# A change to a kernel

A Trainium2 kernel in raw Bass. Each change is traced through the code before it is run; then its result is given, and at the end why.

## The inputs

From the reference program:

~~~python
kernel_name = 'mk_gnn_resnorm_d4_gnn_r8_03eb74'
~~~

The reference program's inputs, by name, type and shape:

~~~text
x: float32 [1250, 1024]
src: int32 [21250]
dst: int32 [21250]
edge_type_8: int32 [21250]
L0_gnn_W: float32 [1024, 1024]
L0_gnn_b: float32 [1024]
L1_gnn_W_self0: float32 [1024, 1024]
L1_gnn_W_neigh0: float32 [1024, 1024]
L1_gnn_b0: float32 [1024]
L1_gnn_W_self1: float32 [1024, 1024]
L1_gnn_W_neigh1: float32 [1024, 1024]
L1_gnn_b1: float32 [1024]
L2_gnn_rms_w: float32 [1024]
L2_gnn_W_down: float32 [1024, 256]
L2_gnn_Wl: float32 [256, 256]
L2_gnn_Wr: float32 [256, 256]
L2_gnn_att: float32 [4, 64]
L2_gnn_W_up: float32 [256, 1024]
L3_gnn_weight: float32 [8, 1024, 1024]
L3_gnn_root: float32 [1024, 1024]
L3_gnn_bias: float32 [1024]
L3_gnn_w_gate: float32 [2048, 1024]
L3_gnn_b_gate: float32 [1024]
~~~

## The kernel

This version passes the check below. Parts that the changes do not touch are left out, as marked.

~~~python
from contextlib import ExitStack
import concourse.bass as bass
from concourse import mybir
F32 = mybir.dt.float32
F32R = mybir.dt.float32r
F16 = mybir.dt.float16
I32 = mybir.dt.int32
ALU = mybir.AluOpType
ACT = mybir.ActivationFunctionType
AX = mybir.AxisListType
N = 1250
D = 1024
NT = 10
EP = 125
ET = 170
NREL = 8
ROWS = [128] * 9 + [98]
HW = [640, 610]
HC = [[(0, 384), (384, 256)], [(0, 384), (384, 226)]]
CH = [(0, 418), (418, 416), (834, 416)]
TPAD = 1280
RPAD = 10240
LN_EPS = 1e-5
RMS_EPS = 1e-6
NEG = -3.0e38
XS = 1024.0
KB = 1024
BASE = 16512
class Sem:
    def __init__(self, h):
        self.h = h
        self.n = 0
class Queue:
    def __init__(self):
        self.items = []
        self.seen = {}
    def wait(self, tok):
        sem, v = tok
        if v > self.seen.get(sem, 0):
            self.seen[sem] = v
            self.items.append(lambda e: e.wait_ge(sem.h, v))
    def put(self, fn, deps, sem, k):
        last = {}
        for s, v in deps:
            last[s] = max(v, last.get(s, 0))
        for t in last.items():
            self.wait(t)
        if sem is None:
            self.items.append(fn)
            return None
        sem.n += k
        self.items.append(lambda e: fn(e).then_inc(sem.h, k))
        return (sem, sem.n)
    def run(self, e):
        for f in self.items:
            f(e)
def program(nc, x, xt, src, dst, ety, w0, b0, ws0, wn0, bb0, ws1, wn1, bb1, rmsw, wdown, wl, wr, att, wup, wupt,
            wrel, root, bias, wgate, bgate, out):
    ctx = ExitStack()
    with ctx:
        def sem(name):
            return Sem(ctx.enter_context(nc.semaphore(name)))
        def at(name, shape, dt, kb):
            return nc.alloc_sbuf_tensor_at(name, shape, dt, offset=BASE + int(kb * KB))
        def dram(name, shape, dt=F32):
            return nc.dram_tensor(name, shape, dt, kind="Internal").ap()
        T0 = [dram(f"T0_{i}", (TPAD, N)) for i in range(3)]
        TR = dram("TR", (RPAD, N))
        EM = dram("EM", (TPAD, N * 4))
        X1 = dram("X1", (N, D))
        X2 = dram("X2", (N, D))
        HD = dram("HD", (N, D))
        ZD = dram("ZD", (N, D))
        BD = dram("BD", (N, N))
        XW = dram("XW", (2, 8, 128, N))
        WW = dram("WW", (2, 8, 128, 2, 2, 128))
        GD = dram("GD", (128, 2, N))
        XL = dram("XL", (N, 256))
        XR = dram("XR", (N, 256))
        PE, DV, AC, PL, SP = Queue(), Queue(), Queue(), Queue(), Queue()
        P, V, A, G = sem("P"), sem("V"), sem("A"), sem("G")
        dmas = []
        def dsem(name):
            s = sem(name)
            dmas.append(s)
            return s
        def pe(fn, *deps):
            return PE.put(fn, deps, P, 1)
        def dv(fn, *deps, chain=True):
            if chain:
                DV.wait((V, V.n))
            return DV.put(fn, deps, V, 1)
        def ac(fn, *deps):
            return AC.put(fn, deps, A, 1)
        def pl(fn, *deps):
            return PL.put(fn, deps, G, 1)
        def dma(q, s, o, i, *deps, scattered=False):
            return q.put(lambda e: e.dma_start(o, i, allow_slow_non_contiguous=scattered), deps, s, 16)
        def barrier(also=()):
            for q in (PE, DV, AC, SP):
                for s in (P, V, A, *bar_dmas, *also):
                    q.wait((s, s.n))
        banks = [ctx.enter_context(nc.psum_tensor(f"ps{i}", [128, 512], F32)) for i in range(8)]
        free = [[] for _ in range(8)]
        turn = [0]
        def bank(n=8):
            b = turn[0] % n
            turn[0] += 1
            return b, banks[b]
        def mm(b, ap, pairs, *deps):
            for t in (*free[b], *deps):
                PE.wait(t)
            n = len(pairs)
            for q, (l, r, *t) in enumerate(pairs):
                for tok in t:
                    PE.wait(tok)
                f = (lambda e, l=l, r=r, q=q: e.matmul(ap, l, r, start=(q == 0), stop=(q == n - 1)))
                tok = PE.put(f, (), P if q == n - 1 else None, 1)
            return tok
# ... lines 120 to 135 left out
        rw = at("rw", [128, 8], F32, 17.625)
# ... lines 137 to 142 left out
        rms = at("rms", [128, 10], F32, 18.15625)
        t10 = at("t10", [128, 10], F32, 18.21875)
        mvb = at("mvb", [128, NT, 2], F32, 18.28125)
        rsd = at("rsd", [128, NT], F32, 18.375)
        vpe = at("vpe", [128, NT], F32, 18.4375)
        nmr = at("nmr", [128, NT], F32, 18.5)
        stb = at("stb", [128, NT, 4, 6], F32, 18.5625)
        O = 19.5
# ... lines 151 to 162 left out
        def fill(s, table, value, r0, r1, *deps):
            n = (r1 - r0) // 128 * (table.shape[1] // 250)
            return dma(SP, s, table[r0:r1, :].rearrange("(p a) (b f) -> p (a b) f", p=128, f=250),
                       value[:, None, :].broadcast_to([128, n, 250]), *deps)
# ... lines 167 to 173 left out
        def pace():
            return paced[-2:-1] or [g_zero]
# ... lines 176 to 235 left out
        def scatter(s, table, w, t, bound, *deps):
            flat = table.rearrange("a b -> (a b)").rearrange("(c d) -> c d", d=1)
            return PL.put(lambda e: e.indirect_dma_start(
                out=flat, out_offset=bass.IndirectOffsetOnAxis(ap=adr[:, w, t:t + 1], axis=0),
                in_=cnt[:, w, t:t + 1], in_offset=None, bounds_check=bound, oob_is_err=True, compute_op=ALU.add),
                deps, s, 16)
# ... lines 242 to 251 left out
        def project(n):
            i, j = n // 2, n % 2
            r, c = ROWS[i], slice(512 * j, 512 * j + 512)
            b, ps = bank(5)
            tok = mm(b, ps[0:r, :], [(xin[:, k, 128 * i:128 * i + r], wt[:, k, c]) for k in range(8)], *t_w0)
            free[b] = [dv(lambda e: e.tensor_tensor(yraw[0:r, i, c], ps[0:r, :], bc[0:r, c], ALU.add), tok, t_b, chain=False)]
# ... lines 258 to 311 left out
        dv(lambda e: e.tensor_copy(deg[0:98, 9:10], dgp[0:98, 0, 9:10]))
        def rsqrt(y, v, t, deps=()):
            s = ac(lambda e: e.activation(y, v, ACT.Sqrt), (V, V.n), *deps)
            dv(lambda e: e.reciprocal(y, y), s)
            dv(lambda e: e.tensor_tensor(t, v, y, ALU.mult))
            dv(lambda e: e.tensor_tensor(t, t, y, ALU.mult))
            dv(lambda e: e.tensor_scalar(out=t, in0=t, scalar1=-0.5, scalar2=1.5, op0=ALU.mult, op1=ALU.add))
            return dv(lambda e: e.tensor_tensor(y, y, t, ALU.mult))
        def stats(i, j, v, deps):
            return dv(lambda e: e.bn_stats(stb[0:ROWS[i], i, j, :], v), *deps, chain=False)
        def aggregate(i, n):
            r = ROWS[i]
            return dv(lambda e: e.bn_aggr(mvb[0:r, i, :], stb[0:r, i, 0:n, :].rearrange("p a b -> p (a b)")))
        def rstd(i0, i1):
            dv(lambda e: e.tensor_scalar(out=vpe[:, i0:i1], in0=mvb[:, i0:i1, 1], scalar1=LN_EPS, scalar2=None, op0=ALU.add))
            rsqrt(rsd[:, i0:i1], vpe[:, i0:i1], nmr[:, i0:i1])
            return dv(lambda e: e.scalar_tensor_tensor(out=nmr[:, i0:i1], in0=mvb[:, i0:i1, 0], scalar=-1.0,
                                                       in1=rsd[:, i0:i1], op0=ALU.mult, op1=ALU.mult))
# ... lines 330 to 348 left out
        NX = 4
        s_xr = [dsem(f"s_xr{i}") for i in range(NX)]
        s_xo = [dsem(f"s_xo{i}") for i in range(NX)]
        def transpose_rows(i, tile, deps, split):
            r = ROWS[i]
            for h in range(2):
                b, ps = bank()
                for t in (*free[b], *deps):
                    PE.wait(t)
                for m in range(4):
                    k = 4 * h + m
                    f = (lambda e, k=k, m=m, ps=ps: e.transpose(
                        ps[:, 128 * m:128 * m + r], tile[0:r, 128 * k:128 * k + 128], ident[0:r, 0:r]))
                    tok = PE.put(f, (), P if m == 3 else None, 1)
                pv = ps[:, :].rearrange("p (m c) -> p m c", m=4)[:, :, 0:r]
                s = (slice(None), slice(4 * h, 4 * h + 4), slice(128 * i, 128 * i + r))
                if split:
                    t = ac(lambda e, pv=pv, s=s: e.activation(xth[s], pv, ACT.Copy), tok)
                    free[b] = [dv(lambda e, pv=pv, s=s: e.tensor_tensor(xtl[s], pv, xth[s].bitcast(F32), ALU.subtract),
                                  t, chain=False)]
                else:
                    free[b] = [ac(lambda e, pv=pv, s=s: e.activation(xT[s], pv, ACT.Copy), tok)]
            return tok
        def turn_counts(d):
            r = ROWS[d]
            for g in range(3):
# ... lines 375 to 378 left out
                for m, k in enumerate(ks):
                    f = (lambda e, m=m, k=k, ps=ps: e.transpose(
                        ps[0:ROWS[k], 128 * m:128 * m + r], bp[0:r, d, 128 * k:128 * k + ROWS[k]].bitcast(F32),
                        ident[0:r, 0:r]))
                    tok = PE.put(f, (), P if k == ks[-1] else None, 1)
                for k0, n, rk in ((4 * g, 4, 128),) if g < 2 else ((8, 1, 128), (9, 1, 98)):
                    pv = ps[0:rk, :].rearrange("p (m c) -> p m c", m=4)[:, k0 - 4 * g:k0 - 4 * g + n, 0:r]
                    o = am[0:rk, k0:k0 + n, 128 * d:128 * d + r]
                    if g == 1:
                        t = dv(lambda e, pv=pv, o=o: e.tensor_copy(o, pv), tok, chain=False)
                    else:
                        t = ac(lambda e, pv=pv, o=o: e.activation(o, pv, ACT.Copy), tok)
                    if k0 <= d < k0 + n:
                        blk = am[0:r, d, 128 * d:128 * d + r]
                        dv(lambda e: e.tensor_tensor(blk, blk.bitcast(F32), ident[0:r, 0:r], ALU.subtract), t, chain=False)
                free[b] = [t]
            return tok
        used = [[t_bp] for _ in range(NX)]
        t_n = {}
        def fill_counts(n):
            for c in filled:
                t = fill(s_z1, TR, zero, 640 * c, 640 * c + 640)
                n -= 1
                if n == 0:
                    break
            return t
        filled = iter(range(16))
        def load_x(i):
            r, a = ROWS[i], i % NX
            t_xr[i] = dma(SP, s_xr[a], zt[a][0:r, :], x[128 * i:128 * i + r, :], *used[a])
# ... lines 409 to 411 left out
        def turn_x1(i):
            used[i % NX].append(transpose_rows(i, zt[i % NX], [t_n[i]], i >= 8))
        for i in range(NT):
            r, a = ROWS[i], i % NX
            for j in range(2):
                b, ps = bank()
                c = slice(512 * j, 512 * j + 512)
                tok = mm(b, ps[0:r, :], [(bp[0:ROWS[k], k, 128 * i:128 * i + r], y[0:ROWS[k], k, c])
                                         for k in range(NT) for y in (yhi, ylo)], t_y[9])
                free[b] = [dv(lambda e, i=i, r=r, a=a, c=c, ps=ps: e.scalar_tensor_tensor(
                    out=zt[a][0:r, c], in0=ps[0:r, :], scalar=dis[0:r, i:i + 1], in1=zt[a][0:r, c],
                    op0=ALU.mult, op1=ALU.add), tok, t_xr[i], chain=False)]
                stats(i, j, zt[a][0:r, c], free[b])
            aggregate(i, 2)
            t_rs = rstd(i, i + 1)
            t_n[i] = ac(lambda e, i=i, r=r, a=a: e.activation(
                zt[a][0:r, :], zt[a][0:r, :], ACT.Identity, scale=rsd[0:r, i:i + 1], bias=nmr[0:r, i:i + 1]), t_rs)
            used[a] = [dma(AC, s_xo[a], X1[128 * i:128 * i + r, :], zt[a][0:r, :], t_n[i])]
            if i > 0:
                turn_x1(i - 1)
                if i + 3 < NT:
                    load_x(i + 3)
            t_z1 = [fill_counts(1)]
        t_bp_read = {}
        turn_x1(9)
        for d in (8, 9, 2, 3, 4, 5, 6, 7, 0, 1):
            t_bp_read[d] = turn_counts(d)
        t_x1 = (P, P.n)
        hhi = at("hhi", [128, NT, 256], F32R, O + 127.5)
        hlo = at("hlo", [128, NT, 256], F32R, O + 137.5)
        wb = [at(f"wb{i}", [128, 2, 8, 256], F32R, O + 147.5 + 16 * i) for i in range(2)]
        wp = [at(f"wp{i}", [128, 8, 128], F32, O + 179.5 + 4 * i) for i in range(2)]
        s_wp = [dsem(f"s_wp{i}") for i in range(2)]
        s_ho = [dsem(f"s_ho{i}") for i in range(5)]
        s_tx = [dsem(f"s_tx{i}") for i in range(5)]
        wp_used = [[t_bp_read[9], t_bd], [t_bp_read[9], t_bd]]
        wb_used = [[t_bp_read[5], t_bd], [t_bp_read[7], t_bd]]
        tt_used = [[] for _ in range(5)]
        wturn, tturn = [0], [0]
        def load_w(w, q, n):
            for m in range(2):
                a = wturn[0] % 2
                wturn[0] += 1
                t0 = dma(SP, s_wp[a], wp[a][:, :, :], w[2 * q + m], *wp_used[a])
                c = slice(128 * m, 128 * m + 128)
                t1 = ac(lambda e, a=a, c=c: e.activation(wb[n][:, 0, :, c], wp[a][:, :, :], ACT.Copy), t0, *wb_used[n])
                t2 = dv(lambda e, a=a, c=c: e.tensor_tensor(wb[n][:, 1, :, c], wp[a][:, :, :],
                                                            wb[n][:, 0, :, c].bitcast(F32), ALU.subtract), t1, chain=False)
                wp_used[a] = [t2]
            return t2
        def three(i, n):
            s = slice(128 * i, 128 * i + ROWS[i])
            return [p for k in range(8) for p in ((xth[:, k, s], wb[n][:, 0, k, :]), (xth[:, k, s], wb[n][:, 1, k, :]),
                                                  (xtl[:, k, s], wb[n][:, 0, k, :]))]
        def sage(ws, wn, t_n, ready, finish):
            t_xi = {0: ready(0)}
            for q in range(4):
                for i in range(NT):
                    r = ROWS[i]
                    if q == 0 and i + 1 < NT:
                        t_xi[i + 1] = ready(i + 1)
                    b, ps = bank()
                    tok = mm(b, ps[0:r, 0:256], three(i, 0), *t_n, *t_xi[i])
                    t1 = ac(lambda e, i=i, r=r, ps=ps: e.activation(hhi[0:r, i, :], ps[0:r, 0:256], ACT.Copy), tok)
                    t_h = dv(lambda e, i=i, r=r, ps=ps: e.tensor_tensor(
                        hlo[0:r, i, :], ps[0:r, 0:256], hhi[0:r, i, :].bitcast(F32), ALU.subtract), t1, chain=False)
                    free[b] = [t_h]
                    if q == 0 and i == 8:
                        t_s = [load_w(ws, 0, 1)]
                wb_used[0] = [tok]
                for i in range(NT):
# ... lines 483 to 486 left out
                                                   for k in range(NT) for h in (hhi, hlo)], t_h, (A, t_am_a), (V, t_am_v))
                    wb_used[1] = [tok]
                    free[b] = [finish(q, i, r, ps, tok)]
                    if i == 3 and q < 3:
                        t_n = [load_w(wn, q + 1, 0)]
                if q < 3:
                    t_s = [load_w(ws, q + 1, 1)]
        def load_bias(v, *deps):
            return dma(SP, s_bc, bc[:, :], v.rearrange("(a n) -> a n", a=1).broadcast_to([128, D]), *deps)
        t_am_a, t_am_v = A.n, V.n
        first = [load_w(wn0, 0, 0)]
        stores = [(s, s.n) for s in s_xo]
        for q in (DV, AC, SP):
            for t in (*stores, t_bd):
                q.wait(t)
        t_b = load_bias(bb0, t_x1)
        s_em = dsem("s_em")
        def split_x1(i):
            if i in (2, 4, 6):
                t_z1.append(fill_counts(2))
            if i >= 8:
                return [(A, t_am_a), (V, t_am_v)]
            s = (slice(None), slice(None), slice(128 * i, 128 * i + 128))
            t = ac(lambda e: e.activation(xth[s], xT[s], ACT.Copy))
            return [dv(lambda e: e.tensor_tensor(xtl[s], xT[s], xth[s].bitcast(F32), ALU.subtract), t, chain=False)]
        t_hd = {}
        def finish_inner(q, i, r, ps, tok):
            a = tturn[0] % 5
            tturn[0] += 1
            cq = slice(256 * q, 256 * q + 256)
            if q > 0 and i in (1, 4, 7):
                c = 3 * q - 3 + i // 3
                fill(s_em, EM, neg, 128 * c, 128 * c + 128, g_neg)
            t = dv(lambda e: e.tensor_tensor(tt[a][0:r, :], ps[0:r, 0:256], bc[0:r, cq], ALU.add),
                   tok, t_b, *tt_used[a], chain=False)
            last = dv(lambda e: e.scalar_tensor_tensor(
                out=tt[a][0:r, :], in0=ps[0:r, 256:512], scalar=dinv[0:r, i:i + 1], in1=tt[a][0:r, :],
                op0=ALU.mult, op1=ALU.add), t, chain=False)
            t = ac(lambda e: e.activation(tt[a][0:r, :], tt[a][0:r, :], ACT.Relu), last)
            t_st = dma(AC, s_ho[a], HD[128 * i:128 * i + r, cq], tt[a][0:r, :], t)
            t_hd.setdefault(i, []).append(t_st)
            tt_used[a] = [t_st]
            return last
        sage(ws0, wn0, first, split_x1, finish_inner)
        s_tr = dsem("s_tr")
        for t in range(ET):
            scatter(s_tr, TR, 1, t, RPAD * N - 1, t_z1[-1], (s_tr, s_tr.n), t_adr[1, t])
        t_tr = (s_tr, s_tr.n)
        t_em = fill(s_em, EM, neg, 1152, 1280)
        NL = 4
# ... lines 537 to 540 left out
        def load_h(i):
            r, a = ROWS[i], i % NL
            t_lt[i] = dma(SP, s_lt[a], lt[a][0:r, :], HD[128 * i:128 * i + r, :], *lt_used[a], *t_hd[i])
# ... lines 544 to 547 left out
        def turn_h(i):
            lt_used[i % NL] = wb_used[1] = [transpose_rows(i, lt[i % NL], [t_lt[i]], True)]
            if i + NL < NT:
                load_h(i + NL)
            return [(A, A.n), (V, V.n)]
        zl = [at(f"zl{i}", [128, D], F32, kb) for i, kb in enumerate(
            (11.75, O + 147.5, O + 151.5, O + 155.5, O + 159.5, O + 179.5, O + 183.5))]
        NZ = len(zl)
# ... lines 556 to 559 left out
        def finish_outer(q, i, r, ps, tok):
            cq = slice(256 * q, 256 * q + 256)
            if q == 3 and i == 0:
                slots = [*tt_used[0], *tt_used[1], *tt_used[2], *tt_used[3]], *[wb_used[0]] * 4, *[wp_used[0] + wp_used[1]] * 2
                for m in range(NZ):
                    rm = ROWS[m]
                    dma(SP, s_zl[m], zl[m][0:rm, 0:768], ZD[128 * m:128 * m + rm, 0:768], *slots[m], *z_rows[m])
                    t_zl[m] = dma(SP, s_zl[m], zl[m][0:rm, 768:1024], X1[128 * m:128 * m + rm, 768:1024])
            kept = q == 3 and i < NZ
            if kept:
                o, t_x = zl[i][0:r, 768:1024], t_zl[i]
            else:
                a = tturn[0] % 5 if q < 3 else i - NZ + 2
                tturn[0] += 1
                o = (tt[a] if q < 3 else t3[i - NZ])[0:r, :]
                t_x = dma(SP, s_tx[a], o, X1[128 * i:128 * i + r, cq], *tt_used[a], *((t_em,) if q == 3 else ()))
            t = dv(lambda e: e.tensor_tensor(o, o, bc[0:r, cq], ALU.add), t_x, t_b, chain=False)
            t = dv(lambda e: e.tensor_tensor(o, o, ps[0:r, 0:256], ALU.add), tok, t, chain=False)
# ... lines 578 to 580 left out
            if not kept:
                z_rows.setdefault(i, []).append(dma(AC, s_ho[a], ZD[128 * i:128 * i + r, cq], o, last))
                tt_used[a] = [z_rows[i][-1], t]
            if q == 3:
# ... lines 585 to 589 left out
        def norm_x2(i, t):
            r, a = ROWS[i], i % NZ
            t_x2[i] = ac(lambda e: e.activation(zl[a][0:r, :], zl[a][0:r, :], ACT.Identity, scale=rsd[0:r, i:i + 1],
                                                bias=nmr[0:r, i:i + 1]), t_rs[i], *t)
            t_st[i] = dma(AC, s_x2[a], X2[128 * i:128 * i + r, :], zl[a][0:r, :], t_x2[i])
        t_rs, t_st = {}, {}
        wd = at("wd", [128, 8, 256], F32, O + 127.5)
        wlr = at("wlr", [128, 2, 2, 256], F32, O + 135.5)
        xd = at("xd", [128, 2, N], F32, O + 94.5)
        wds = at("wds", [128, 2, 8, 256], F32R, O + 78.5)
        xlx = at("xlx", [128, NT, 4, 65], F32, O + 150)
        xrn = at("xrn", [128, NT, 256], F32, O + 160.25)
        atb = at("atb", [128, 256], F32, O + 171)
        zg = at("zg", [128, NT, 256], F32, O + 104.5)
        zh = at("zh", [128, NT, 256], F32, O + 114.5)
        ed = at("ed", [128, NT, 4], F32, O + 187.5)
        s_wd = dsem("s_wd")
        sage(ws1, wn1, first, turn_h, finish_outer)
        t_l1 = (P, P.n)
        dma(SP, s_wd, rw[:, :], rmsw.rearrange("(k p) -> p k", p=128), scattered=True)
        dma(SP, s_wd, wd[:, :, :], wdown.rearrange("(k p) n -> p k n", p=128), t_l1)
        dma(SP, s_wd, wlr[:, 0, :, :], wl.rearrange("(k p) n -> p k n", p=128))
        dma(SP, s_wd, wlr[:, 1, :, :], wr.rearrange("(k p) n -> p k n", p=128))
        t_wd = dma(SP, s_wd, atb[:, :],
                   att.rearrange("h d -> (h d)").rearrange("(a n) -> a n", a=1).broadcast_to([128, 256]), t_l1)
        dv(lambda e: e.tensor_tensor(t10[:, :], rsd[:, :], rsd[:, :], ALU.mult))
        dv(lambda e: e.tensor_tensor(t10[:, :], t10[:, :], mvb[:, :, 1], ALU.mult))
        dv(lambda e: e.tensor_scalar(out=vpe[:, :], in0=t10[:, :], scalar1=RMS_EPS, scalar2=None, op0=ALU.add))
        t_rms = rsqrt(rms[:, :], vpe[:, :], t10[:, :])
        t = dv(lambda e: e.tensor_tensor(wd[:, :, :], wd[:, :, :], rw[:, :, None].broadcast_to([128, 8, 256]), ALU.mult), t_wd)
        t = ac(lambda e: e.activation(wds[:, 0, :, :], wd[:, :, :], ACT.Copy), t)
        t_wd2 = dv(lambda e: e.tensor_tensor(wds[:, 1, :, :], wd[:, :, :], wds[:, 0, :, :].bitcast(F32), ALU.subtract), t)
        for i in range(NT):
            t_p = transpose_rows(i, zl[i % NZ], [t_x2[i]], True)
            n = i + NZ
            if n < NT:
                r, a = ROWS[n], n % NZ
                t = dma(SP, s_zl[a], zl[a][0:r, :], ZD[128 * n:128 * n + r, :], t_p, t_st[i], *z_rows[n])
                norm_x2(n, (t,))
            if i in (3, 6, 9):
                c0, cn = CH[i // 3 - 1]
                t_xt = (V, V.n)
                for o in range(2):
                    b, ps = bank()
                    oo = slice(128 * o, 128 * o + 128)
                    tok = mm(b, ps[:, 0:cn], [p for k in range(8) for p in (
                        (wds[:, 0, k, oo], xth[:, k, c0:c0 + cn]), (wds[:, 0, k, oo], xtl[:, k, c0:c0 + cn]),
                        (wds[:, 1, k, oo], xth[:, k, c0:c0 + cn]))], t_wd2, t_xt)
                    free[b] = [ac(lambda e, o=o, c0=c0, cn=cn, ps=ps: e.activation(
                        xd[:, o, c0:c0 + cn], ps[:, 0:cn], ACT.Copy), tok)]
        t_xd = (A, A.n)
        t_kept = [t_st[i] for i in range(NT)]
        t_on = dv(lambda e: e.memset(xlx[:, :, :, 64:65], 1.0), t_p, *t_kept)
        s_xl = dsem("s_xl")
        for i in range(NT):
            r = ROWS[i]
            b, ps = bank()
            for w in range(2):
                tok = mm(b, ps[0:r, 256 * w:256 * w + 256],
                         [(xd[:, k, 128 * i:128 * i + r], wlr[:, w, k, :]) for k in range(2)], t_xd, t_wd)
            dv(lambda e, i=i, r=r, ps=ps: e.tensor_scalar(
                out=xlx[0:r, i, :, 0:64], in0=ps[0:r, 0:256].rearrange("p (h d) -> p h d", h=4), scalar1=rms[0:r, i:i + 1],
                scalar2=None, op0=ALU.mult), tok, chain=False)
            t0 = dv(lambda e, i=i, r=r, ps=ps: e.tensor_scalar(
                out=xrn[0:r, i, :], in0=ps[0:r, 256:512], scalar1=rms[0:r, i:i + 1], scalar2=None, op0=ALU.mult),
                chain=False)
            free[b] = [t0]
            dma(AC, s_xl, XL[128 * i:128 * i + r, :].rearrange("p (h d) -> p h d", h=4), xlx[0:r, i, :, 0:64], t0)
            t_xl = dma(AC, s_xl, XR[128 * i:128 * i + r, :], xrn[0:r, i, :], t0)
        def logits(z, tmp, tgt, m, xa, xb, *deps):
            pr = z.shape[0]
            dv(lambda e: e.tensor_tensor(z, xa, xb, ALU.add), *deps, chain=False)
            dv(lambda e: e.scalar_tensor_tensor(out=tmp.rearrange("p m f -> p (m f)"), in0=z.rearrange("p m f -> p (m f)"),
                                                scalar=0.2, in1=z.rearrange("p m f -> p (m f)"), op0=ALU.mult,
                                                op1=ALU.max))
            dv(lambda e: e.tensor_tensor(z, tmp, atb[0:pr, None, :].broadcast_to([pr, m, 256]), ALU.mult))
            return dv(lambda e: e.tensor_reduce(out=tgt, in_=z.rearrange("p m (h d) -> p (m h) d", h=4), axis=AX.X,
                                                op=ALU.add))
        for i0, i1, r in ((0, 9, 128), (9, 10, 98)):
            t_ed = diag_logits(dv, zg, zh, ed, atb, xlx, xrn, i0, i1, r, t_wd)
        s_ed = dsem("s_ed")
        diag = EM.rearrange("a (b h) -> (a b) h", h=4)
# ... lines 672 to 675 left out
        def weights(tiles, raw, parts, sems, raw_used, parts_used):
            t_raw, t_hi, t_w = {}, {}, {}
            def load(n):
                if n < len(tiles):
                    t_raw[n] = dma(SP, sems[n % 3], raw[n % 3][:, :, :], tiles[n], *raw_used[n % 3])
            def hi(n):
                if n < len(tiles):
                    t_hi[n] = ac(lambda e: e.activation(parts[n % 3][:, 0, :, :], raw[n % 3][:, :, :], ACT.Copy),
                                 t_raw[n], *parts_used[n % 3])
            def lo(n):
                if n < len(tiles):
                    t_w[n] = dv(lambda e: e.tensor_tensor(parts[n % 3][:, 1, :, :], raw[n % 3][:, :, :],
                                                          parts[n % 3][:, 0, :, :].bitcast(F32), ALU.subtract),
                                t_hi[n], chain=False)
                    raw_used[n % 3] = [t_w[n]]
# ... lines 691 to 711 left out
        def meanwhile():
# ... lines 713 to 730 left out
            for n in range(16):
# ... lines 732 to 753 left out
                for g in range(2):
                    f = (lambda e, g=g, ps=ps: e.transpose(
                        ps[:, 128 * g:128 * g + 128], wa_t[:, 128 * g:128 * g + 128], ident[:, :]))
                    tok = PE.put(f, (), P if g else None, 1)
                wa_used = [tok]
                whl_used2[n % 3][:] = [tok]
                a = n % 2
                pv = ps[:, 0:256].rearrange("p (g c) -> p g c", g=2)
                t = ac(lambda e, pv=pv, a=a: e.activation(wb_t[a][:, 0, :, :], pv, ACT.Copy), tok, *wb_used[a])
                t = dv(lambda e, pv=pv, a=a: e.tensor_tensor(wb_t[a][:, 1, :, :], pv, wb_t[a][:, 0, :, :].bitcast(F32),
                                                             ALU.subtract), t, *wb_used[a], chain=False)
                free[b] = [t]
                wb_used[a] = [dma(AC, s_ww[a], WW[n // 8, n % 8], wb_t[a][:, :, :, :].bitcast(F32), t)]
                lo2(n + 2)
                yield
        NB = 5
# ... lines 770 to 776 left out
        LAG = 8
        def put_logits(t):
            PL.put(lambda e: e.indirect_dma_start(
                out=diag, out_offset=bass.IndirectOffsetOnAxis(ap=adr[:, 0, t:t + 1], axis=0),
                in_=ee[:, t, :], in_offset=None, bounds_check=TPAD * N - 1, oob_is_err=True),
                (t_ee[t], t_dg, (s_sc, s_sc.n)), s_sc, 16)
# ... lines 783 to 807 left out
        pb = [at(f"pb{i}", [128, N], F32, O + 40 + 4.90625 * i) for i in range(6)]
        NPT = 11
        pt = [at(f"pt{i}", [128, 4, 128], F32, O + 128 + 2 * i) for i in range(NPT)]
        gn = at("gn", [128, NT, 256], F32, O + 160.25)
        gT = at("gT", [128, 2, N], F32, O + 170.25)
        wu = at("wu", [128, 2, D], F32, O + 180.25)
        mx = at("mx", [128, 2, 4], F32, O + 69.5)
        rd = at("rd", [128, 2, 4], F32, O + 69.5625)
        s_eb = [dsem(f"s_eb{i}") for i in range(2)]
        t_exp, t_eb, eb_used, t_max = {}, {}, [[], []], {}
        pt_used = [[] for _ in range(NPT)]
        pb_used = [[] for _ in range(6)]
        pturn = [0]
        parts_of, t_sum, t_gn = {}, {}, {}
        def load_logits(i):
            r, a = ROWS[i], i % 2
            t_eb[i] = dma(SP, s_eb[a], eb[a][0:r, :, :], EM[128 * i:128 * i + r, :].rearrange("p (s h) -> p s h", h=4),
                          t_sc, *eb_used[a])
            t_nb[i] = dma(SP, s_nb[a], nb[a][0:r, :], BD[128 * i:128 * i + r, :], *nb_used[a])
        nb = [at(f"nb{i}", [128, N], F32, 1 + 5 * i) for i in range(2)]
        s_nb = [dsem(f"s_nb{i}") for i in range(2)]
        t_nb, nb_used = {}, [[], []]
        def maxima(i, h):
            r, a = ROWS[i], i % 2
            t_max[i, h] = dv(lambda e: e.tensor_reduce(
                out=mx[0:r, a, h:h + 1], in_=eb[a][0:r, :, h], axis=AX.X, op=ALU.max, negate=True),
                t_eb[i], *eb_used[a], chain=False)
        def exponentials(i, h):
            r, a, n = ROWS[i], i % 2, (4 * i + h) % 6
            t = ac(lambda e: e.activation(pb[n][0:r, :], eb[a][0:r, :, h], ACT.Exp, bias=mx[0:r, a, h:h + 1]),
                   t_max[i, h], *pb_used[n])
            if h == 3:
                eb_used[a] = [t]
            weigh_by = (lambda e: e.tensor_tensor(pb[n][0:r, :], pb[n][0:r, :], nb[a][0:r, :], ALU.mult))
            t_exp[i, h] = dv(weigh_by, t, t_nb[i], chain=False) if h == 3 else pl(weigh_by, t, t_nb[i])
            if h == 3:
                nb_used[a] = [t_exp[i, 2], t_exp[i, 3]]
        def turn_over(i, h):
            r, s = ROWS[i], (4 * i + h) % 6
            parts_of[i, h] = []
            for g in range(3):
                ks = list(range(4 * g, min(4 * g + 4, NT)))
                b, ps = bank(6)
                for t in (*free[b], t_exp[i, h]):
                    PE.wait(t)
                for m, k in enumerate(ks):
                    f = (lambda e, m=m, k=k, ps=ps: e.transpose(
                        ps[0:ROWS[k], 128 * m:128 * m + r], pb[s][0:r, 128 * k:128 * k + ROWS[k]], ident[0:r, 0:r]))
                    tok = PE.put(f, (), P if k == ks[-1] else None, 1)
                n = pturn[0] % NPT
                pturn[0] += 1
                for kk, rk in ([(ks, 128)] if g < 2 else [(ks[0:1], 128), (ks[1:2], 98)]):
                    m0 = kk[0] - ks[0]
                    pv = ps[0:rk, :].rearrange("p (m c) -> p m c", m=4)[:, m0:m0 + len(kk), 0:r]
                    o = pt[n][0:rk, m0:m0 + len(kk), 0:r]
                    if g == 1 or (g == 0 and h % 2):
                        last = ac(lambda e, o=o, pv=pv: e.activation(o, pv, ACT.Copy), tok, *pt_used[n])
                    else:
                        last = dv(lambda e, o=o, pv=pv: e.tensor_copy(o, pv), tok, *pt_used[n], chain=False)
                free[b] = [last]
                parts_of[i, h] += [(n, k, m, last) for m, k in enumerate(ks)]
            pb_used[s] = [tok]
        def weighted_sum(i, h):
            r, b = ROWS[i], 6 + i % 2
            prs = parts_of[i, h]
            tok = mm(b, banks[b][0:r, 65 * h:65 * h + 65],
                     [(pt[n][0:ROWS[k], m, 0:r], xlx[0:ROWS[k], k, h, :]) for n, k, m, _ in prs], *[p[3] for p in prs])
            for n, _, _, _ in prs:
                pt_used[n] = [tok]
            t_sum[i] = tok
        def normalise(i):
            r, a, b = ROWS[i], i % 2, 6 + i % 2
            pv = banks[b][0:r, 0:260].rearrange("p (h c) -> p h c", h=4)
            dv(lambda e: e.tensor_scalar(out=rd[0:r, a, :], in0=pv[:, :, 64], scalar1=1e-16, scalar2=None, op0=ALU.add),
               t_sum[i], chain=False)
            dv(lambda e: e.reciprocal(rd[0:r, a, :], rd[0:r, a, :]))
            t_gn[i] = dv(lambda e: e.tensor_tensor(
                gn[0:r, i, :].rearrange("p (h d) -> p h d", h=4), pv[:, :, 0:64],
                rd[0:r, a, :, None].broadcast_to([r, 4, 64]), ALU.mult))
            free[b] = [t_gn[i]]
        def turn_back(i):
            r = ROWS[i]
            b, ps = bank(6)
            for t in (*free[b], t_gn[i]):
                PE.wait(t)
            for k in range(2):
                f = (lambda e, k=k: e.transpose(
                    ps[:, 128 * k:128 * k + r], gn[0:r, i, 128 * k:128 * k + 128], ident[0:r, 0:r]))
                tok = PE.put(f, (), P if k == 1 else None, 1)
            free[b] = [ac(lambda e: e.activation(
                gT[:, :, 128 * i:128 * i + r], ps[:, 0:256].rearrange("p (k c) -> p k c", k=2)[:, :, 0:r], ACT.Copy), tok)]
        load_logits(0)
        load_logits(1)
        t_wu = dma(SP, s_wd, wu[:, :, :], wup.rearrange("(k p) n -> p k n", p=128), t_sc)
        for h in range(4):
            maxima(0, h)
        exponentials(0, 0)
        exponentials(0, 1)
        heads = [(i, h) for i in range(NT) for h in range(4)]
        for g, (i, h) in enumerate(heads):
            turn_over(i, h)
            if g + 2 < len(heads):
                i2, h2 = heads[g + 2]
                exponentials(i2, h2)
                if h2 == 3 and i2 + 2 < NT:
                    load_logits(i2 + 2)
            if i + 1 < NT:
                maxima(i + 1, h)
            if g > 1:
                weighted_sum(*heads[g - 2])
            if h == 2 and i > 0:
                normalise(i - 1)
            if h == 3 and i > 0:
                turn_back(i - 1)
        weighted_sum(NT - 1, 2)
        weighted_sum(NT - 1, 3)
        normalise(NT - 1)
        turn_back(NT - 1)
        t_gT = (A, A.n)
        z3 = [at(f"z3{i}", [128, D], F32, O + 4 * i) for i in range(NT)]
        s_2l = dsem("s_2l")
        t_2l = [dma(SP, s_2l, z3[i][0:ROWS[i], :], X2[128 * i:128 * i + ROWS[i], :], *eb_used[0],
                    *(eb_used[1] if i > 3 else ())) for i in range(NT)][-1]
        bar_dmas = [*s_eb, s_wd]
        barrier()
# ... lines 933 to 940 left out
        NA = 3
# ... lines 942 to 961 left out
        def load_counts(n, k):
            (h, rel), q, rk = halves[n], (NT * n + k) % NA, ROWS[k]
            w = HW[h]
            t0 = dma(SP, s_ar[q], ar[q][0:rk, 0:w], TR[rel * N + 128 * k:rel * N + 128 * k + rk, 640 * h:640 * h + w],
                     t_tr, *ar_used[q])
            t = ac(lambda e: e.activation(a16[n % 2][0:rk, k, 0:w], ar[q][0:rk, 0:w], ACT.Copy), t0, t_pad[n % 2],
                   *a_free[n % 2])
            ar_used[q] = [t]
            return t
# ... lines 971 to 977 left out
        def norm_x3(tiles):
            for q in tiles:
                r = ROWS[q]
                t = ac(lambda e, r=r, q=q: e.activation(z3[q][0:r, :], z3[q][0:r, :], ACT.Identity,
                                                        scale=rsd[0:r, q:q + 1], bias=nmr[0:r, q:q + 1]), t_rs)
                t = ac(lambda e, r=r, q=q: e.mul(xh[0:r, q, :], z3[q][0:r, :], XS), t)
                t = dv(lambda e, r=r, q=q: e.scalar_tensor_tensor(
                    out=xo[0:r, q, :], in0=z3[q][0:r, :], scalar=XS, in1=xh[0:r, q, :], op0=ALU.mult,
                    op1=ALU.subtract), t, chain=False)
            return t
# ... lines 988 to 1005 left out
        def load_ws(p, o):
            n = ws_n[0] % 6
            ws_n[0] += 1
            return n, dma(PL, s_ws[n], ws[n][:, :, :, :], WW[p, o], *ws_used[n])
        def up(n, o0, cn):
            return [p for k in range(2) for p in ((ws[n][:, 0, k, :], gs[:, 0, k, o0:o0 + cn]),
                                                  (ws[n][:, 0, k, :], gs[:, 1, k, o0:o0 + cn]),
                                                  (ws[n][:, 1, k, :], gs[:, 0, k, o0:o0 + cn]))]
# ... lines 1014 to 1053 left out
        def split_m(f, c, o0, cn, src_ap, *deps):
            t = ac(lambda e: e.activation(mh[:, f, o0:o0 + cn], src_ap, ACT.Copy), *deps)
            t = dv(lambda e: e.tensor_tensor(ml[:, f, o0:o0 + cn], src_ap, mh[:, f, o0:o0 + cn].bitcast(F32),
                                             ALU.subtract), t, chain=False)
            t_m[c, f] = t
            return t
# ... lines 1060 to 1086 left out
            def evac(o, c, c0, o0, cn, b, ps, tok):
                q = tmp_n[0] % 3
                tmp_n[0] += 1
                t = dv(lambda e: e.tensor_tensor(tmp[q][:, 0:cn], ps[:, 0:cn], ib[:, o0:o0 + cn], ALU.mult), tok, chain=False)
                free[b] = [t]
                av = acc[:, o, c0:c0 + cn]
                if rel == 0:
                    dv(lambda e: e.scalar_tensor_tensor(out=av, in0=tmp[q][:, 0:cn], scalar=brel[:, o:o + 1], in1=av,
                                                        op0=ALU.add, op1=ALU.add), t, t_br, t_sc3[8 * (c0 // 640) + o])
                else:
                    dv(lambda e: e.tensor_tensor(av, tmp[q][:, 0:cn], av, ALU.add), t)
            return evac
        def total_counts(n, t):
            return dv(lambda e: e.tensor_reduce(out=asum[:, 0:HW[halves[n][0]]],
                                                in_=a16[n % 2][:, :, 0:HW[halves[n][0]]].rearrange("p k d -> p d k"),
                                                axis=AX.X, op=ALU.add), t)
# ... lines 1103 to 1126 left out
        on = [at(f"on{i}", [128, D], F32, O + 80 + 4 * i) for i in range(2)]
# ... lines 1128 to 1140 left out
        def gate_load(h, o):
            n = gate_n[0]
            gate_n[0] += 1
            q, a, w = n % 2, n % 3, HW[h]
            t0 = dma(PL, s_ws[q], ws[q][:, :, :, :], WW[1, o], *ws_used[q])
            t1 = dma(SP, s_xs[a], xs[a][:, 0:w], XW[1, o, :, 640 * h:640 * h + w], *xs_used[a])
            t_xw[h, o] = q, a, t0, pl(lambda e: e.tensor_tensor(xs[a][:, 0:w], xs[a][:, 0:w], rsb[:, 640 * h:640 * h + w],
                                                               ALU.mult), t1)
        def x_turned(o, tiles, ps):
            for m, i in enumerate(tiles):
                r = ROWS[i]
                for q, x in enumerate((xh, xo)):
                    PE.items.append(lambda e, m=m, i=i, r=r, q=q, x=x: e.matmul(
                        ps[:, 128 * m:128 * m + r], x[0:r, i, 128 * o:128 * o + 128], ident16[0:r, 0:r],
                        start=(q == 0), stop=(q == 1))) if (m, q) != (len(tiles) - 1, 1) else None
            return PE.put(lambda e: e.matmul(ps[:, 128 * m:128 * m + r], x[0:r, i, 128 * o:128 * o + 128],
                                             ident16[0:r, 0:r], start=False, stop=True), (), P, 1)
# ... lines 1158 to 1169 left out
            def more(o, o0, cn):
                return up(t_xw[h, o][0], o0, cn)
# ... lines 1172 to 1246 left out
        def _(e):
            SP.run(e)
        @block.tensor
        def _(e):
            PE.run(e)
        @block.vector
        def _(e):
            DV.run(e)
        @block.scalar
        def _(e):
            AC.run(e)
        @block.gpsimd
        def _(e):
            PL.run(e)
def diag_logits(dv, zg, zh, ed, atb, xlx, xrn, i0, i1, r, dep):
    for i in range(i0, i1):
        dv(lambda e, i=i: e.tensor_tensor(zg[0:r, i, :].rearrange("p (h d) -> p h d", h=4), xlx[0:r, i, :, 0:64],
                                          xrn[0:r, i, :].rearrange("p (h d) -> p h d", h=4), ALU.add), dep)
        dv(lambda e, i=i: e.scalar_tensor_tensor(out=zh[0:r, i, :], in0=zg[0:r, i, :], scalar=0.2, in1=zg[0:r, i, :],
                                                 op0=ALU.mult, op1=ALU.max))
        dv(lambda e, i=i: e.tensor_tensor(zg[0:r, i, :], zh[0:r, i, :], atb[0:r, :], ALU.mult))
        t = dv(lambda e, i=i: e.tensor_reduce(out=ed[0:r, i, :], in_=zg[0:r, i, :].rearrange("p (h d) -> p h d", h=4),
                                              axis=AX.X, op=ALU.add))
    return t
_INS = ["x", "x_t", "src", "dst", "edge_type_8", "L0_gnn_W", "L0_gnn_b", "L1_gnn_W_self0", "L1_gnn_W_neigh0", "L1_gnn_b0",
        "L1_gnn_W_self1", "L1_gnn_W_neigh1", "L1_gnn_b1", "L2_gnn_rms_w", "L2_gnn_W_down", "L2_gnn_Wl", "L2_gnn_Wr",
        "L2_gnn_att", "L2_gnn_W_up", "W_up_t", "L3_gnn_weight", "L3_gnn_root", "L3_gnn_bias", "L3_gnn_w_gate", "L3_gnn_b_gate"]
_TILED = ("L1_gnn_W_self0", "L1_gnn_W_neigh0", "L1_gnn_W_self1", "L1_gnn_W_neigh1", "L3_gnn_weight", "L3_gnn_root", "L3_gnn_w_gate")
def kernel(**inputs):
# ... lines 1276 to 1280 left out
    for name in _INS:
# ... lines 1282 to 1289 left out
        args.append(nc.dram_tensor(f"in_{name}", a.shape, mybir.dt.from_np(a.dtype), kind="ExternalInput").ap())
    args.append(nc.dram_tensor("out_0", (N, D), F32, kind="ExternalOutput").ap())
# ... lines 1292 to 1295 left out
~~~

## The check

Each version is built for the chip and then run in the instruction-level simulator with its race detector on. The run must end, and the outputs must be finite and agree with the reference within bounds. A version can fail by a data race, a semaphore race, a deadlock, NaN or inf, wrong values, a read of memory that it has not written, or a refusal by the build. The simulator fills memory that was never written with NaN and refuses most reads of bytes that still belong to an earlier tile. The race detector takes semaphore waits and drains, with what follows from them, as order. Queue order serves between TensorE's matmuls and transposes, except in the row-tile case below; on another engine it does not order a compute instruction's write after an earlier compute instruction's read, whatever the distance. It also counts as data races, when nothing orders them, two engines on one PSUM bank and 32-partition quadrant, reads included; two matmuls from different row tiles of one tiling mode into one bank and quadrant; and two Pool instructions in which different Q7 cores both read or both write the same 16 partitions, the cores being counted from each operand's start partition. A wait on an engine's compute instruction covers its earlier compute instructions. Most reads of SBUF or PSUM bytes last written under another tensor's name are refused, padding included.

## Change 1, to the kernel above

~~~diff
--- before.py
+++ after.py
@@ -431,7 +431,8 @@
                 turn_x1(i - 1)
                 if i + 3 < NT:
                     load_x(i + 3)
-            t_z1 = [fill_counts(1)]
+            if i < 7:
+                t_z1 = [fill_counts(1)]
         t_bp_read = {}
         turn_x1(9)
         for d in (8, 9, 2, 3, 4, 5, 6, 7, 0, 1):
@@ -502,8 +503,6 @@
         t_b = load_bias(bb0, t_x1)
         s_em = dsem("s_em")
         def split_x1(i):
-            if i in (2, 4, 6):
-                t_z1.append(fill_counts(2))
             if i >= 8:
                 return [(A, t_am_a), (V, t_am_v)]
             s = (slice(None), slice(None), slice(128 * i, 128 * i + 128))
@@ -514,6 +513,8 @@
             a = tturn[0] % 5
             tturn[0] += 1
             cq = slice(256 * q, 256 * q + 256)
+            if q == 0 and i < 9:
+                t_z1.append(fill_counts(1))
             if q > 0 and i in (1, 4, 7):
                 c = 3 * q - 3 + i // 3
                 fill(s_em, EM, neg, 128 * c, 128 * c + 128, g_neg)
@@ -612,13 +613,6 @@
         dma(SP, s_wd, wlr[:, 1, :, :], wr.rearrange("(k p) n -> p k n", p=128))
         t_wd = dma(SP, s_wd, atb[:, :],
                    att.rearrange("h d -> (h d)").rearrange("(a n) -> a n", a=1).broadcast_to([128, 256]), t_l1)
-        dv(lambda e: e.tensor_tensor(t10[:, :], rsd[:, :], rsd[:, :], ALU.mult))
-        dv(lambda e: e.tensor_tensor(t10[:, :], t10[:, :], mvb[:, :, 1], ALU.mult))
-        dv(lambda e: e.tensor_scalar(out=vpe[:, :], in0=t10[:, :], scalar1=RMS_EPS, scalar2=None, op0=ALU.add))
-        t_rms = rsqrt(rms[:, :], vpe[:, :], t10[:, :])
-        t = dv(lambda e: e.tensor_tensor(wd[:, :, :], wd[:, :, :], rw[:, :, None].broadcast_to([128, 8, 256]), ALU.mult), t_wd)
-        t = ac(lambda e: e.activation(wds[:, 0, :, :], wd[:, :, :], ACT.Copy), t)
-        t_wd2 = dv(lambda e: e.tensor_tensor(wds[:, 1, :, :], wd[:, :, :], wds[:, 0, :, :].bitcast(F32), ALU.subtract), t)
         for i in range(NT):
             t_p = transpose_rows(i, zl[i % NZ], [t_x2[i]], True)
             n = i + NZ
@@ -626,6 +620,10 @@
                 r, a = ROWS[n], n % NZ
                 t = dma(SP, s_zl[a], zl[a][0:r, :], ZD[128 * n:128 * n + r, :], t_p, t_st[i], *z_rows[n])
                 norm_x2(n, (t,))
+            if i == 3:
+                t = dv(lambda e: e.tensor_tensor(wd[:, :, :], wd[:, :, :], rw[:, :, None].broadcast_to([128, 8, 256]), ALU.mult), t_wd)
+                t = ac(lambda e: e.activation(wds[:, 0, :, :], wd[:, :, :], ACT.Copy), t)
+                t_wd2 = dv(lambda e: e.tensor_tensor(wds[:, 1, :, :], wd[:, :, :], wds[:, 0, :, :].bitcast(F32), ALU.subtract), t)
             if i in (3, 6, 9):
                 c0, cn = CH[i // 3 - 1]
                 t_xt = (V, V.n)
@@ -638,6 +636,10 @@
                     free[b] = [ac(lambda e, o=o, c0=c0, cn=cn, ps=ps: e.activation(
                         xd[:, o, c0:c0 + cn], ps[:, 0:cn], ACT.Copy), tok)]
         t_xd = (A, A.n)
+        dv(lambda e: e.tensor_tensor(t10[:, :], rsd[:, :], rsd[:, :], ALU.mult))
+        dv(lambda e: e.tensor_tensor(t10[:, :], t10[:, :], mvb[:, :, 1], ALU.mult))
+        dv(lambda e: e.tensor_scalar(out=vpe[:, :], in0=t10[:, :], scalar1=RMS_EPS, scalar2=None, op0=ALU.add))
+        t_rms = rsqrt(rms[:, :], vpe[:, :], t10[:, :])
         t_kept = [t_st[i] for i in range(NT)]
         t_on = dv(lambda e: e.memset(xlx[:, :, :, 64:65], 1.0), t_p, *t_kept)
         s_xl = dsem("s_xl")
@@ -823,6 +825,8 @@
             r, a = ROWS[i], i % 2
             t_eb[i] = dma(SP, s_eb[a], eb[a][0:r, :, :], EM[128 * i:128 * i + r, :].rearrange("p (s h) -> p s h", h=4),
                           t_sc, *eb_used[a])
+        def load_bp(i):
+            r, a = ROWS[i], i % 2
             t_nb[i] = dma(SP, s_nb[a], nb[a][0:r, :], BD[128 * i:128 * i + r, :], *nb_used[a])
         nb = [at(f"nb{i}", [128, N], F32, 1 + 5 * i) for i in range(2)]
         s_nb = [dsem(f"s_nb{i}") for i in range(2)]
@@ -839,9 +843,18 @@
             if h == 3:
                 eb_used[a] = [t]
             weigh_by = (lambda e: e.tensor_tensor(pb[n][0:r, :], pb[n][0:r, :], nb[a][0:r, :], ALU.mult))
-            t_exp[i, h] = dv(weigh_by, t, t_nb[i], chain=False) if h == 3 else pl(weigh_by, t, t_nb[i])
-            if h == 3:
+            if h < 3:
+                t_exp[i, h] = pl(weigh_by, t, t_nb[i])
+            else:
+                late.append((i, a, weigh_by, t))
+        late = []
+        def weigh_late():
+            while late:
+                i, a, f, t = late.pop()
+                t_exp[i, 3] = dv(f, t, t_nb[i], chain=False)
                 nb_used[a] = [t_exp[i, 2], t_exp[i, 3]]
+                if i + 2 < NT:
+                    load_bp(i + 2)
         def turn_over(i, h):
             r, s = ROWS[i], (4 * i + h) % 6
             parts_of[i, h] = []
@@ -898,16 +911,19 @@
                 gT[:, :, 128 * i:128 * i + r], ps[:, 0:256].rearrange("p (k c) -> p k c", k=2)[:, :, 0:r], ACT.Copy), tok)]
         load_logits(0)
         load_logits(1)
+        load_bp(0)
+        load_bp(1)
         t_wu = dma(SP, s_wd, wu[:, :, :], wup.rearrange("(k p) n -> p k n", p=128), t_sc)
         for h in range(4):
             maxima(0, h)
-        exponentials(0, 0)
-        exponentials(0, 1)
+        for h in range(3):
+            exponentials(0, h)
         heads = [(i, h) for i in range(NT) for h in range(4)]
         for g, (i, h) in enumerate(heads):
             turn_over(i, h)
-            if g + 2 < len(heads):
-                i2, h2 = heads[g + 2]
+            weigh_late()
+            if g + 3 < len(heads):
+                i2, h2 = heads[g + 3]
                 exponentials(i2, h2)
                 if h2 == 3 and i2 + 2 < NT:
                     load_logits(i2 + 2)
~~~

### Trace

1. Hunks in order.
- First row loop: `fill_counts(1)` only for `i < 7` (table `TR`, source `zero`, `s_z1`, SP queue).
- `split_x1`: its three `fill_counts(2)` calls go.
- `finish_inner`: one `fill_counts(1)` for `q == 0 and i < 9`.
- After the second `sage`: the `rms` chain and the `wd`/`wds` block leave their place.
- The `wd`/`wds` block reappears at `i == 3` of the transpose loop.
- The `rms` chain (`t10`, `vpe`, `rms`) reappears after `t_xd`.
- `load_logits` loses the `nb` load, which becomes `load_bp` (`s_nb`, `nb`).
- `exponentials`: the h = 3 product is put in `late`; `weigh_late` issues it on DV and loads `nb` for i+2.
- Driver: lookahead 3 instead of 2 over `pb` (6 slots), `mx`, `eb`, `nb`.

2. Are all 16 blocks of `TR` still filled? `filled = iter(range(16))`, and each call with n = 1 takes one c and breaks. The first loop takes c = 0..6, and `finish_inner` at q = 0 takes c = 7 (i = 0) to c = 15 (i = 8). 7 + 9 = 16, as 10 + 6 before. The last block covers rows 9600 to 10240 = `RPAD`. No call meets an exhausted iterator, so `t` is always bound.

3. Does the scatter wait for all of them? `scatter(s_tr, TR, ..., t_z1[-1], ...)` is emitted after `sage(ws0, ...)`. `t_z1[-1]` is then the token of c = 15, whose value is the total of `s_z1`; a total is reached only when every fill has landed. No printed wait names a middle value. `t_z1` is a list of `program`, so `append` from the closure is legal.

4. Could `zero` be overwritten while the later fills still read it? Its allocation is not printed. The old fills of `split_x1(6)` were emitted in the first half of q = 0, and only the scatter waits on `s_z1` among the printed lines. Writes of `tt`, `hhi` and `wb` named no token of those fills. The new fills precede the same scatter wait. SP order is not used for the scatter's wait; the completion count is.

5. The `wd` block. Question: does every reader find `wds` written? At i = 3, `transpose_rows(3)` runs, then the three operations set `t_wd2`, then `if i in (3, 6, 9)` builds the first products with `t_wd2, t_xt`. `t_xt = (V, V.n)` is taken after `t_wd2`. Trips 6 and 9 reuse the same token. The reads of `rw` and `wd` wait `t_wd`, the total of five DMAs on `s_wd`, and the `wd` load waited `t_l1`. So bytes that `sage` matmuls read earlier under `wds` (O+78.5 to O+94.5) are released before the AC write, through DV's wait on `t_wd`.

6. Did the transposes for i = 0..2 depend on DV waits of the removed block? `xth` is written by AC after `tok`, a PE transpose behind all `sage` matmuls in the PE queue, and a wait on it covers the earlier PE reads. `xtl` is written by DV after that AC token, so the same wait covers it transitively. The PSUM bank is read by AC, then by DV after AC, then released by `free[b]`. Nothing came from the removed block.

7. The `rms` chain. It reads `rsd`, `mvb[:, :, 1]`, written in `finish_outer` (partly left out) and complete by the default chain wait on `(V, V.n)`. Between the old and new place only `norm_x2` touches `rsd` and `nmr`, and it reads them. Writing `vpe` needs the AC `Sqrt` reads of `rstd` to be over; DV's reciprocal there waited on that `Sqrt`. `rsqrt` passes `(V, V.n)` to AC and `s` back.

8. Who orders the first reads of `rms`? The row loop uses `scalar1=rms[0:r, i:i + 1]` with `chain=False` and only `tok`. The Trainium skill's VectorE page says that a same-engine read after write needs a semaphore despite the DRAIN, so queue order alone would be a fault. Formerly the chained `wd` multiplication gave the wait. Now `t_on = dv(lambda e: e.memset(...), t_p, *t_kept)` follows the last `rsqrt` operation with chain on, so DV waits for V at the count of `t_rms` before the memset and everything after it. That line closes it. `t_xd = (A, A.n)` is taken before the `Sqrt`, but the last `xd` copy is already counted.

9. `nb` loads at the start. SP sees `load_logits(0)`, `load_logits(1)`, then `load_bp(0)`, `load_bp(1)`. `load_bp` names no `t_sc`, but SP has passed the `t_sc` wait in `load_logits(0)`. The functions are defined before `nb`, `s_nb` and `t_nb`, yet called after them.

10. Are all tokens defined when used under lookahead 3? Before the loop: exponentials (0,0), (0,1), (0,2), with maxima (0,0..3). g = 0: `turn_over(0,0)`, `weigh_late` is empty, exponentials(0,3), `load_logits(2)`, maxima(1,0). g = 1: `turn_over(0,1)`, `weigh_late` sets `t_exp[0,3]` and `load_bp(2)`, then exponentials(1,0), whose `t_max[1,0]` came at g = 0. g = 2 uses `t_max[1,1]` from g = 1; g = 3 uses `t_max[1,2]`; g = 4 uses `t_max[1,3]` from g = 3. `turn_over(0,3)` at g = 3 finds `t_exp[0,3]`.
Middle: (5,0) is g = 20, exponentials(5,3); g = 21 issues its product and `load_bp(7)`. `t_nb[7]` is first wanted by exponentials(7,0) at g = 25. Last: exponentials(9,3) at g = 36, product at g = 37, read at g = 39. No key is missing, and `late` never holds more than one entry.

11. `pb` slots. At g, exponentials writes slot (g+3) % 6. The former holder is head g−3, whose `pb_used[s] = [tok]` was set at iteration g−3. For g = 3: head 6, slot 0, waits the transposes of head 0. The AC write is ordered. The lambda holds `n`, `r`, `a` of its own call, so the delayed product addresses the right slot, and it waits `t`, its exponential.

12. `eb`, `mx` and `nb` reuse. `load_logits(i2 + 2)` follows exponentials(i2,3), so `eb_used[a]` is that AC token; it covers earlier exponentials, which waited the maxima. maxima(i+1,h) at (i,h) waits `eb_used` of exponential (i−1,3), emitted at (i−1,0), so `mx` is not overwritten early. `load_bp(i + 2)` waits `t_exp[i, 2]` on Pool, covering h = 0 and 1, and `t_exp[i, 3]` on DV. Both are set just before.

13. Pool keeps only the h < 3 products, all SBUF operands from partition 0, so each core keeps its own partitions. The moved DV product has SBUF operands starting at partition 0 and touches no PSUM.

14. Can a queue lock? Each added wait is on a token emitted earlier in one linear program, and each queue keeps emission order, so no cycle can form. At the tail, the `z3` loads wait `eb_used`, now exponentials (8,3) and (9,3), the same final readers. `barrier` omits `s_nb` and G, but the last `nb` load is consumed by DV and Pool products whose results PE waited for, which P covers.

15. No fault was found. The riskiest new access is the `chain=False` read of `rms` in the row loop, closed by the chained memset `t_on`; next is the delayed `nb` read, closed by `nb_used` in `weigh_late`. Remaining doubt lies in left-out lines, such as the place of `zero`. The forecast is a pass.

Verdict before the run: it passes the check (chance of passing: 92 in 100).

### Result

The version passed the check.

## Why change 1 passed

A near version failed with a data race:

~~~text
RaceCondition: Single-core race (core 0)
WRITE(nb0_180) without proper synchronization with prior op READ(nb0_180) which is Pool instruction #867, but this WRITE is only synchronized with Pool instructions through #865. The current op is SDMA packets on HWDGE queue of SP (qSPDynamicHW) engines 0,1,2,3,4,5,6,7,8,9,10,11,12,13,14,15 (#239 on engine 0).
Prior Instruction I-37316 :  PL TensorTensor wait:S[A]>=409 out=[dt.float32@pb2_160_set:[[1250, 128], [1, 1250]]] in=[dt.float32@pb2_160_set:[[1250, 128], [1, 1250]], dt.float32@nb0_180_set:[[1250, 128], [1, 1250]]] op=AluOpType.mult  update:S[G]++1
[cut]
~~~

From that version to this one:

~~~diff
--- before.py
+++ after.py
@@ -826,4 +826,6 @@
             t_eb[i] = dma(SP, s_eb[a], eb[a][0:r, :, :], EM[128 * i:128 * i + r, :].rearrange("p (s h) -> p s h", h=4),
                           t_sc, *eb_used[a])
+        def load_bp(i):
+            r, a = ROWS[i], i % 2
             t_nb[i] = dma(SP, s_nb[a], nb[a][0:r, :], BD[128 * i:128 * i + r, :], *nb_used[a])
         nb = [at(f"nb{i}", [128, N], F32, 1 + 5 * i) for i in range(2)]
@@ -852,4 +854,6 @@
                 t_exp[i, 3] = dv(f, t, t_nb[i], chain=False)
                 nb_used[a] = [t_exp[i, 2], t_exp[i, 3]]
+                if i + 2 < NT:
+                    load_bp(i + 2)
         def turn_over(i, h):
             r, s = ROWS[i], (4 * i + h) % 6
@@ -908,4 +912,6 @@
         load_logits(0)
         load_logits(1)
+        load_bp(0)
+        load_bp(1)
         t_wu = dma(SP, s_wd, wu[:, :, :], wup.rearrange("(k p) n -> p k n", p=128), t_sc)
         for h in range(4):
~~~

The weak place is the reuse of `nb`. Row i and row i+2 share a slot, and the row's last reader, the h = 3 product, is now delayed into `late`. So `nb_used[a] = [t_exp[i, 2], t_exp[i, 3]]` is set one head after `exponentials(i, 3)`.

In the near version the `nb` load still stood in `load_logits`, called right after `exponentials(i2, 3)`. It unpacked `*nb_used[a]` before `weigh_late` refreshed it: empty for rows 2 and 3, and otherwise the tokens of row i−2. No token in it named row i's products. Through `eb_used` and AC's copies in `turn_over(i, 0)`, SP was ordered after row i's h = 0 product only. The message names this kind of pair: a write of `nb0_180` by SP's DMA against Pool's multiply reading it. It does not give the row. `pb2` with `nb0` fits (0,2), (2,0), (6,2) or (8,0), but no load of `nb0` follows row 8, and (2,0) is an h = 0 product, which SP's order does reach. That leaves (0,2) or (6,2), with #865 as the same row's h = 0 product.

`load_bp(i + 2)`, placed after the assignment, takes both fresh tokens. The Pool token covers h = 0 and 1, and the DV token covers h = 3. Before the change, `exponentials` issued the h = 3 product and set `nb_used` before `load_logits` ran.

The deciding rule is the check's: a DMA's write must be ordered after every earlier compute read of the same bytes by semaphore waits or drains, with what follows from them. The waits come from the code, and the near run's message confirms it.

On a chip. No chip run of this version is shown, and a pass in the simulator leaves that open.

The trace in hindsight. The forecast was right. Step 12 decided it: `load_bp(i + 2)` waits for Pool's `t_exp[i, 2]` and DV's `t_exp[i, 3]`.

One slip in step 12: "Both are set just before." Only `t_exp[i, 3]` is. `t_exp[i, 2]` is set two heads earlier (for row 5, at g = 19 against g = 21), and for row 0 before the loop. The order is unharmed.

Step 4 rested on the unprinted allocation of `zero` and guessed from the older fills; step 7 leaned on the partly left-out `finish_outer`. The pass settles both doubts for the simulator. Step 15 ranked `rms` above `nb`; the near run shows a real race at `nb`, while removing the chained `t_on` is not run.

To carry over. When a buffer's last reader is deferred, check that the refill is emitted after the list of reader tokens is refreshed, because the wait list is unpacked when the DMA is emitted.
